# A change to a kernel

A Trainium2 kernel in raw Bass. Each change is traced through the code before it is run; then its result is given, and at the end why.

## The inputs

From the reference program:

~~~python
kernel_name = 'mk_perceiver_d2_seqx_r2_9aad09'
~~~

The reference program's inputs, by name, type and shape:

~~~text
x: float32 [16, 64, 512]
ctx_512: float32 [16, 1601, 256]
L0_xattn_Wq: float32 [512, 512]
L0_xattn_bq: float32 [512]
L0_xattn_Wk: float32 [256, 512]
L0_xattn_bk: float32 [512]
L0_xattn_Wv: float32 [256, 512]
L0_xattn_bv: float32 [512]
L0_xattn_Wo: float32 [512, 512]
L0_xattn_bo: float32 [512]
L0_attn_W_logA: float32 [16, 1, 32]
L0_attn_b_logA: float32 [16, 1]
L0_attn_W_XBC: float32 [16, 160, 32]
L0_attn_b_XBC: float32 [16, 160]
L0_attn_W_gate: float32 [16, 32, 32]
L0_attn_b_gate: float32 [16, 32]
L0_attn_W_out: float32 [512, 512]
L0_attn_b_out: float32 [512]
L0_ffn_router_w: float32 [16, 512]
L0_ffn_router_b: float32 [16]
L0_ffn_w1: float32 [2048, 512]
L0_ffn_b1: float32 [2048]
L0_ffn_w2: float32 [512, 2048]
L0_ffn_b2: float32 [512]
L1_xattn_Wq: float32 [512, 512]
L1_xattn_bq: float32 [512]
L1_xattn_Wk: float32 [256, 512]
L1_xattn_bk: float32 [512]
L1_xattn_Wv: float32 [256, 512]
L1_xattn_bv: float32 [512]
L1_attn_Wq: float32 [512, 64]
L1_attn_Wk: float32 [512, 64]
L1_attn_Wv: float32 [512, 512]
L1_ffn_w_gate: float32 [1536, 512]
L1_ffn_w_up: float32 [1536, 512]
L1_ffn_w_down: float32 [512, 1536]
~~~

## The kernel

This version passes the check below. Parts that the changes do not touch are left out, as marked.

~~~python
from contextlib import ExitStack
import numpy as np
import concourse.bass as bass
from concourse import mybir
F32 = mybir.dt.float32
BF16 = mybir.dt.bfloat16
I16 = mybir.dt.int16
U16 = mybir.dt.uint16
ALU = mybir.AluOpType
ACT = mybir.ActivationFunctionType
AX = mybir.AxisListType.X
P = 128
B, L, D = 16, 64, 512
TOK = B * L
NT = TOK // P
# ... lines 16 to 18 left out
H, DH = 16, D // 16
# ... lines 20 to 24 left out
QW = 401
QUARTERS = [(0, QW)] + [(QW + (QW - 1) * c, QW - 1) for c in range(3)]
NKP = 4 * QW
# ... lines 28 to 38 left out
QMAX = 32767.0
class Kit:
    def __init__(self, nc, d, out):
# ... lines 42 to 45 left out
        self.picks = nc.dram_tensor("head_picks", (P, H * P), BF16, kind="Internal").ap()
# ... lines 47 to 51 left out
    def sb(self, ctx, name, shape, dt=F32):
        return ctx.enter_context(self.nc.sbuf_tensor(name, shape, dt))
    def ps(self, ctx, name, shape, dt=F32):
        return ctx.enter_context(self.nc.psum_tensor(name, shape, dt))
    def sem(self, ctx, name):
        self.used.append(self.nc.alloc_semaphore(name=name))
        return self.used[-1]
# ... lines 59 to 73 left out
class Norm:
    def __init__(self, k, ctx, name, x, ident, banks, xT, loaded=None, xhat=None, split=None, home=None):
        self.split = split
        self.x, self.ident, self.banks, self.xT = x, ident, banks, xT
# ... lines 78 to 100 left out
        before = NT if self.loaded else 0
# ... lines 102 to 150 left out
    def low_on_vector(self, dve):
        for t in range(NT):
            c = slice(t * P, (t + 1) * P)
            dve.wait_ge(self.s_xT, t + 1)
            dve.tensor_tensor(self.split[1][:, :, c], self.xT[:, :, c], self.split[0][:, :, c],
                              ALU.subtract).then_inc(self.s_low, 1)
class SharedNorm(Norm):
# ... lines 158 to 180 left out
    def on_scalar(self, nc, act):
        self.root_on_scalar(nc, act)
        act.wait_ge(self.s_shift, 1)
        for t in range(self.HALF, NT):
            nc.scalar.activation(self.xhat[:, t, :], self.x[:, t, :], ACT.Identity, bias=self.shift[:, t:t + 1],
                                 scale=self.rstd[:, t, :]).then_inc(self.s_hat_act, 1)
# ... lines 187 to 211 left out
NPT = len(PTILES)
NKT = NPT * P
# ... lines 214 to 234 left out
def ring_events(b, p):
    g = RING_BASE[b] + sum(1 for s in PLANS[b][:p] for e in s if e[0] != "pv")
    groups = 0
# ... lines 238 to 246 left out
def cross0_batches(k, ident, tri, low, qT, wk, wv, bk, catT, bvT, wo):
    nc, d = k.nc, k.d
    with ExitStack() as ctx:
# ... lines 250 to 263 left out
        ph_of = [a[:, 0:2 * NKT].bitcast(BF16).rearrange("p (u h n) -> p u h n", u=2, h=2) for a in homes]
# ... lines 265 to 270 left out
        home_x = k.x
# ... lines 272 to 284 left out
        picks = pT[:].rearrange("p u h t n -> p (u h t n)")[:, 0:H * P].rearrange("p (h n) -> p h n", h=H)
# ... lines 286 to 296 left out
        s_pick = k.sem(ctx, "q0_picks_set")
        s_kept = k.sem(ctx, "q0_picks_kept")
# ... lines 299 to 306 left out
        spilled = k.sem(ctx, "x0_q_spilled")
# ... lines 308 to 310 left out
        set_ph = k.sem(ctx, "x0_prob_pad_set")
# ... lines 312 to 325 left out
        inv_done = k.sem(ctx, "x0_inv_done")
        sum_done = k.sem(ctx, "x0_sum_done")
# ... lines 328 to 334 stand in the diff
        PAIRS = NPAIR * B
        LAST = PAIRS - NPAIR
# ... lines 337 to 343 stand in the diff
                if b >= B:
                    return
# ... lines 346 to 349 left out
            def load_queries(b, free):
                if b >= B:
# ... lines 352 to 357 left out
            xv = d["x"].rearrange("(t p) n -> p t n", p=P)
            for n in range(2):
                sp.dma_start(x[:, 4 * n:4 * n + 4, :], xv[:, 4 * n:4 * n + 4, :]).then_inc(s_x[n], 16)
# ... lines 361 to 365 left out
            load_chunk(0, 0, None)
            load_chunk(0, 1, None)
# ... lines 368 to 376 stand in the diff
                             qT[32 * a:32 * a + 32].rearrange("p b h m q -> p b (h m q)")).then_inc(spilled, 16)
            sp.wait_ge(spilled, 64)
            load_queries(0, None)
            load_queries(1, None)
            load_chunk(1, 0, 3)
            load_chunk(1, 1, 4)
# ... lines 383 to 388 stand in the diff
                    u = g % 2
                    sp.wait_ge(ph_done, g + 1)
                    if g >= 2:
                        sp.wait_ge(pv_done, g - 1)
                    ph = ph_of[g >= LAST]
# ... lines 394 to 399 left out
                    if g == LAST - 3:
                        sp.wait_ge(clo_done, 4 * B)
                        sp.dma_start(bo, d["L0_xattn_bo"].partition_broadcast(P)).then_inc(bo_in, 16)
                    if g == LAST + 2:
                        sp.wait_ge(ring_free, OUT + 1)
                        for n in range(2):
# ... lines 406 to 412 stand in the diff
                        load_queries(b + 1, NPAIR * b)
                    if p == 3:
                        load_chunk(b + 2, 1, 4 * b + 8)
                    if p == 6:
                        load_chunk(b + 2, 2, 4 * b + 9)
                    if p == 7:
# ... lines 419 to 425 stand in the diff
            pool.memset(ident[:], 0.0).then_inc(s_const, 1)
            pool.wait_ge(s_const, 1)
# ... lines 428 to 435 left out
            def high_part(b, c, ready):
# ... lines 437 to 439 left out
                pool.tensor_tensor(chi[:, :, QW * c:QW * c + n], stage[:, c % 2, :, 0:n],
                                   zero[:].unsqueeze(2).broadcast_to([P, KC, n]), ALU.add).then_inc(chi_done, 1)
            def low_part(b, c):
                n = QUARTERS[c][1]
                at = slice(QW * c, QW * c + n)
                pool.wait_ge(chi_done, 4 * b + c + 1)
                pool.tensor_tensor(clo[:, :, at], stage[:, c % 2, :, 0:n], chi[:, :, at],
# ... lines 447 to 452 stand in the diff
                pool.affine_select(out=picks, in_=picks, compare_op=ALU.not_equal, fill=1.0, base=-32 * n,
                                   pattern=[[-1, H], [0, P]], channel_multiplier=1).then_inc(s_pick, 1)
# ... lines 455 to 462 left out
            pool.affine_select(out=low[:], in_=low[:], compare_op=ALU.is_ge, fill=FAR, base=0,
                               pattern=[[-1, P]], channel_multiplier=1).then_inc(s_const, 1)
# ... lines 465 to 474 stand in the diff
            splits = {0: [("high", 1, 2)], 1: [("low", 1, 2)], 2: [("high", 1, 3)], 3: [("low", 1, 3)],
                      5: [("high", 2, 0)], 6: [("low", 2, 0)], 7: [("high", 2, 1), ("low", 2, 1)]}
            for b in range(B):
                for p in range(NPAIR):
                    g = NPAIR * b + p
                    for part, ahead, c in splits.get(p, ()):
                        if b + ahead < B:
# ... lines 482 to 490 left out
                    ph = ph_of[g >= LAST]
                    pool.tensor_tensor(ph[:, g % 2, 1, 0:NKP], prob[:, g % 2, :], ph[:, g % 2, 0, 0:NKP],
                                       ALU.subtract).then_inc(pl_done, 1)
# ... lines 494 to 620 left out
        def _(act):
# ... lines 622 to 639 left out
            def high(g):
# ... lines 641 to 643 left out
                elif g == 0:
                    act.wait_ge(set_ph, 4)
                nc.scalar.copy(ph_of[g >= LAST][:, g % 2, 0, 0:NKP], prob[:, g % 2, :]).then_inc(ph_done, 1)
# ... lines 647 to 650 left out
            for b, plan in enumerate(PLANS):
                for p in range(len(plan)):
# ... lines 653 to 655 left out
                    for e, g, vector in ring_events(b, p):
# ... lines 657 to 666 left out
                        if e[0] == "out":
                            act.wait_ge(hi_done, g)
                            act.wait_ge(ring_full, g + 1)
                            nc.scalar.copy(shares_of[e[1] == B - 1], ring[g % RING][:, 4 * L:8 * L]).then_inc(hi_done, 1)
# ... lines 671 to 678 left out
        def _(dve):
# ... lines 680 to 694 left out
            def project_lo(n, par, g):
                kind, c, m = PROJ[n]
                dve.wait_ge(hi_done, g + 1)
                if kind == "K":
                    n0, w = QW * c, QUARTERS[c][1]
                    dve.scalar_tensor_tensor(
                        kT[:, par, 1, m, n0:n0 + w], ring[g % RING][:, 0:w],
                        bk[:, KD * turned(c) + m:KD * turned(c) + m + 1],
                        kT[:, par, 0, m, n0:n0 + w], ALU.add, ALU.subtract).then_inc(ring_free, 1)
                else:
                    kw = PTILES[m][1]
                    dve.tensor_tensor(v[0:kw, par, m, :, 1, :],
                                      ring[g % RING][0:kw, :].rearrange("p (h d) -> p h d", h=H),
                                      v[0:kw, par, m, :, 0, :], ALU.subtract).then_inc(ring_free, 1)
            def inverse(g):
# ... lines 710 to 716 stand in the diff
                                  ALU.add).then_inc(x_done, 1)
                if t < NT - 1:
                    k.tile_stats(dve, home_x, t, (x_done, t + 1))
                else:
                    dve.wait_ge(x_done, NT)
            def summed(g):
                dve.wait_ge(pv_done, g + 1)
                dve.tensor_reduce(sums_of[g >= LAST][:, g % NPAIR, :], pv[:, 0:2 * L].rearrange("p (s q) -> p q s", s=2), AX,
                                  ALU.add).then_inc(sum_done, 1)
            def low_of_last():
# ... lines 727 to 729 left out
                ph = ph_of[1]
                dve.tensor_tensor(ph[:, u, 1, 0:NKP], prob[:, u, :], ph[:, u, 0, 0:NKP],
                                  ALU.subtract).then_inc(pl_last, 1)
            half = ident[:].rearrange("p (h s d) -> p h s d", h=2, s=2)
            norm.on_vector(dve)
            dve.wait_ge(s_ident, 1)
            dve.tensor_tensor(fold[:], half[:, :, 0, :], half[:, :, 1, :], ALU.add).then_inc(fold_set, 1)
# ... lines 737 to 740 left out
            for w, f in ((wk, wkf), (wv, wvf)):
                dve.tensor_tensor(w[:, 1], f, w[:, 0], ALU.subtract).then_inc(s_split, 1)
            dve.wait_ge(s_w, 32)
            dve.wait_ge(set_done, 7)
            for n, (m, c) in enumerate(qgroups):
                dve.wait_ge(s_q, n + 1)
                dve.tensor_scalar(qf[:, n % 2, :], quarter[2 + n % 2], bq[:, m:m + 1], float(DH) ** -0.5,
                                  ALU.add, ALU.mult).then_inc(s_qf, 1)
# ... lines 749 to 753 left out
                dve.tensor_tensor(rows[:, :, 1, :], part, rows[:, :, 0, :], ALU.subtract).then_inc(s_qlo, 1)
# ... lines 755 to 761 left out
            for b, plan in enumerate(PLANS):
                for p in range(len(plan)):
                    pair = NPAIR * b + p
                    if b < B:
                        dve.wait_ge(s_done, pair + 1)
                        dve.tensor_reduce(nmax[:, pair % 2:pair % 2 + 1], scores, mybir.AxisListType.XY, ALU.max,
                                          negate=True).then_inc(max_done, 1)
                    if 3 <= pair < PAIRS + 3:
# ... lines 770 to 777 stand in the diff
                            if vector:
                                project_hi(e[1], 1 - b % 2, g)
                            project_lo(e[1], 1 - b % 2, g)
                        elif e[0] == "out":
                            dve.wait_ge(hi_done, g + 1)
                            dve.tensor_tensor(catT[:, :, L * e[1]:L * e[1] + L],
                                              ring[g % RING][:, 0:4 * L].rearrange("p (n q) -> p n q", n=4),
                                              shares_of[e[1] == B - 1].rearrange("p (n q) -> p n q", n=4), ALU.mult).then_inc(ring_free, 1)
                        elif e[0] in ("tile", "bias"):
# ... lines 787 to 792 left out
                            to, to_add = (kept[t], bo) if t < NT - 1 else (home_x[:, t, :], home_x[:, t, :])
# ... lines 794 to 796 left out
                                w = slice(n, n + D // 2)
                                dve.tensor_tensor(to[:, w], ring[g % RING][:, w], to_add[:, w], ALU.add).then_inc(done, 1)
# ... lines 799 to 806 stand in the diff
NS = 64
XA = P + 4
SETS = (6, 0, 2)
def state_space(k, ident, tri, x):
    nc, d = k.nc, k.d
    with ExitStack() as ctx:
# ... lines 813 to 843 left out
        banks = [two[n // 2][:, 512 * (n % 2):512 * (n % 2) + 512] for n in range(8)]
# ... lines 845 to 886 left out
        def _(pool):
# ... lines 888 to 891 left out
            for i in range(16):
# ... lines 893 to 896 left out
                pool.tensor_tensor(fw_parts[:, u, 0], fw[:, u], zero[:].broadcast_to([P, 1024]), ALU.add).then_inc(s_fhi, 1)
                pool.wait_ge(s_fhi, i + 1)
                pool.tensor_tensor(fw_parts[:, u, 1], fw[:, u], fw_parts[:, u, 0], ALU.subtract).then_inc(s_flo, 1)
# ... lines 900 to 942 left out
        def _(pe):
# ... lines 944 to 965 left out
            for n, (w, g, c) in enumerate(steps):
# ... lines 967 to 971 left out
                for a in range(4):
                    r, half = slice(32 * a, 32 * a + 32), NS * ((a + c) % 2)
# ... lines 974 to 1003 left out
            for n, (t, g) in enumerate(units):
# ... lines 1005 to 1016 left out
                for a in range(4):
                    half = NS * ((a + t // 4) % 2)
# ... lines 1019 to 1034 left out
        def _(act):
# ... lines 1036 to 1051 left out
            for n in range(len(units)):
# ... lines 1053 to 1055 left out
                nc.scalar.activation(dec[:, n % 2], banks[n % 2][:].rearrange("p (a i) -> p a i", a=4), ACT.Exp,
                                     scale=-1.0).then_inc(s_dec, 1)
# ... lines 1058 to 1124 left out
NB, BW = 16, 128
# ... lines 1126 to 1128 left out
def block_ffn(k, ident, x, wqk, bqk):
    nc, d = k.nc, k.d
    with ExitStack() as ctx:
# ... lines 1132 to 1158 left out
        banks = [k.ps(ctx, f"f_bank{n}", [P, 512]) for n in range(8)]
        dq = Dequant(k, ctx, k.sb(ctx, "f_stage", [P, 2, 2048]))
# ... lines 1161 to 1183 left out
        groups = [(blk, c) for c in range(2) for blk in range(NB)]
        SECOND = 10
        AHEAD = 4
        hidden_banks = [banks[n] for n in (3, 4, 5, 7, 2, 6)]
        @block.sync
        def _(sp):
# ... lines 1190 to 1193 left out
            sp.dma_start(sel[:].rearrange("p h n -> p (h n)"), k.picks[0:NB]).then_inc(s_in, 16)
# ... lines 1195 to 1198 left out
            def late_weights():
                sp.wait_ge(s_h, len(groups))
# ... lines 1201 to 1203 left out
            dq.on_sync(sp, dq.EARLY + 6, late_weights)
            sp.wait_ge(s_in, 80)
        @block.gpsimd
        def _(pool):
# ... lines 1208 to 1211 left out
            for n, (blk, c) in enumerate(groups):
                pool.wait_ge(s_hhi, n + 1)
                if n == NB - 4:
# ... lines 1215 to 1224 stand in the diff
                pe.wait_ge(norm.s_xT, t + 1)
                for j in range(KD):
                    last = pe.matmul(banks[2 + 4 * (t // 4)][:, NB * (t % 4):NB * (t % 4) + NB], xT[:, j, t * P:(t + 1) * P], rw[:, j, :],
# ... lines 1228 to 1237 left out
            def hidden(n):
                blk, c = groups[n]
# ... lines 1240 to 1251 left out
            def masks(n):
                blk, c = groups[n]
# ... lines 1254 to 1260 left out
            for n in range(AHEAD - 1):
                hidden(n)
            turned_masks(0)
            hidden(AHEAD - 1)
# ... lines 1265 to 1275 left out
            pe.wait_ge(s_hlo, len(groups))
# ... lines 1277 to 1330 left out
        def _(dve):
# ... lines 1332 to 1335 left out
            dve.tensor_reduce(order[:, 0, :], lower[:], AX, ALU.add).then_inc(s_order, 1)
# ... lines 1337 to 1340 left out
            def softmax(c):
                dve.wait_ge(s_r, c + 1)
                z, p, s = logit[:, tiles(c), :], prob[:, tiles(c), :], stat[:, :, tiles(c)]
                dve.tensor_tensor(z, banks[2 + 4 * c][:, 0:4 * NB].rearrange("p (t n) -> p t n", t=4),
                                  rb[:].unsqueeze(1).broadcast_to([P, 4, NB]), ALU.add).then_inc(s_v[c], 1)
                dve.wait_ge(s_v[c], 1)
                dve.tensor_reduce(s[:, 0], z, AX, ALU.max).then_inc(s_v[c], 1)
                dve.wait_ge(s_v[c], 2)
                dve.tensor_tensor(z, z, wide(s[:, 0]), ALU.subtract).then_inc(s_v[c], 1)
                dve.wait_ge(s_e, c + 1)
                dve.tensor_reduce(s[:, 1], p, AX, ALU.add).then_inc(s_v[c], 1)
                dve.wait_ge(s_v[c], 4)
                dve.reciprocal(s[:, 2], s[:, 1]).then_inc(s_v[c], 1)
                dve.wait_ge(s_v[c], 5)
                dve.tensor_tensor(p, p, wide(s[:, 2]), ALU.mult).then_inc(s_v[c], 1)
            def compared(c):
                p = prob[:, tiles(c), :]
                dve.wait_ge(s_v[c], 6)
                dve.tensor_tensor(beats[:, 0], p.unsqueeze(2).broadcast_to([P, 4, NB, NB]),
                                  p.unsqueeze(3).broadcast_to([P, 4, NB, NB]), ALU.is_ge).then_inc(s_v[c], 1)
            def below(c):
                dve.wait_ge(s_v[c], 7)
                dve.tensor_tensor(beats[:, 1], beats[:, 0], lower[:].unsqueeze(1).broadcast_to([P, 4, NB, NB]),
                                  ALU.mult).then_inc(s_v[c], 1)
            def beaten(c):
                dve.wait_ge(s_v[c], 8)
                dve.tensor_reduce(rank[:, 0, tiles(c), :], beats[:, 1], AX, ALU.add).then_inc(s_v[c], 1)
            def beating(c):
                dve.wait_ge(s_v[c], 8)
                dve.tensor_reduce(rank[:, 1, tiles(c), :], beats[:, 1].rearrange("p t i j -> p t j i"), AX,
                                  ALU.add).then_inc(s_v[c], 1)
            def masked_of(c):
                dve.wait_ge(s_v[c], 10)
                dve.tensor_tensor(rank[:, 2, tiles(c), :], rank[:, 0, tiles(c), :], rank[:, 1, tiles(c), :],
                                  ALU.subtract).then_inc(s_v[c], 1)
                dve.wait_ge(s_v[c], 11)
                dve.wait_ge(s_order, 1)
                dve.scalar_tensor_tensor(mask[:, tiles(c), :], rank[:, 2, tiles(c), :], float(NB - 1 - TOPK),
                                         order[:].broadcast_to([P, 4, NB]), ALU.add, ALU.is_lt).then_inc(s_v[c], 1)
            def turned_mask(c):
                dve.wait_ge(s_mtt, c + 1)
                dve.tensor_scalar(maskT[:, 512 * c:512 * c + 512], banks[c][0:NB, :], -1.0, OFF,
                                  ALU.add, ALU.mult).then_inc(s_mtc, 1)
# ... lines 1384 to 1396 left out
            for n in range(len(groups)):
                if n == SECOND:
                    turned_mask(1)
                if n >= NB and n - NB < NT:
# ... lines 1401 to 1415 stand in the diff
def cross1(k, ident, x, wqk, bqk):
    nc, d = k.nc, k.d
# ... lines 1418 to 1431 left out
        banks = [k.ps(ctx, f"yq_bank{n}", [P, 512]) for n in range(8)]
# ... lines 1433 to 1672 left out
DQ = 64
def self1(k, ident, low, x, wug, wd, w_in):
    nc, d = k.nc, k.d
    with ExitStack() as ctx:
# ... lines 1677 to 1685 left out
        banks = [k.ps(ctx, f"s_bank{n}", [P, 512]) for n in range(8)]
# ... lines 1687 to 1775 left out
        def _(act):
# ... lines 1777 to 1779 left out
            def exps(c):
                act.wait_ge(s_b, c + 1)
                for t in range(HALF * c, HALF * c + HALF):
                    nc.scalar.activation(prob[:, t, :], sc[:, t, :], ACT.Exp, bias=stat[:, 1, t:t + 1],
                                         scale=float(DQ) ** -0.5, accum_out=stat[:, 2, t:t + 1]).then_inc(s_e, 1)
# ... lines 1785 to 1792 left out
        def _(dve):
# ... lines 1794 to 1798 left out
            for c in range(2):
                part = slice(HALF * c, HALF * c + HALF)
                dve.wait_ge(s_s, c + 1)
                dve.tensor_tensor(sc[:, part, :], banks[4 + c][:].rearrange("p (t n) -> p t n", t=HALF),
                                  low[:].unsqueeze(1).broadcast_to([P, HALF, P]), ALU.add).then_inc(s_sc, 1)
                dve.wait_ge(s_sc, c + 1)
                dve.tensor_reduce(stat[:, 0, part], sc[:, part, :], AX, ALU.max).then_inc(s_m, 1)
                dve.wait_ge(s_m, c + 1)
                dve.tensor_scalar(stat[:, 1, part], stat[:, 0, part], -float(DQ) ** -0.5, None, ALU.mult).then_inc(s_b, 1)
# ... lines 1808 to 1812 left out
            dve.reciprocal(stat[:, 3, :], stat[:, 2, :]).then_inc(s_r, 1)
            dve.wait_ge(s_r, 1)
            for t in range(NT):
                dve.wait_ge(s_o, t + 1)
                dve.scalar_tensor_tensor(x[:, t, :], banks[2 + t % 2][:], stat[:, 3, t:t + 1], x[:, t, :],
                                         ALU.mult, ALU.add).then_inc(s_x, 1)
                k.tile_stats(dve, x, t, (s_x, t + 1))
NF = 1536
MF = NF // P
QB = 32
WCOLS = NF * D // P
class Dequant:
    MATRICES = ("L1_ffn_w_up", "L1_ffn_w_gate", "L1_ffn_w_down")
    SLOTS, PARTS = 4, 3
    EARLY = 17
    FIRST = 5
    def __init__(self, k, ctx, stage):
# ... lines 1830 to 1834 left out
        self.scale = k.sb(ctx, "w_scale", [P, self.SLOTS, 2, 512 // QB])
        self.parts = k.sb(ctx, "w_parts", [P, self.PARTS, 2, 512], BF16)
        self.s_in = [k.sem(ctx, f"w_in{n}") for n in range(self.SLOTS)]
        self.s_unit = k.sem(ctx, "w_units")
        self.s_back = k.sem(ctx, "w_scaled")
        self.s_turn = [k.sem(ctx, f"w_turned{n}") for n in range(self.PARTS)]
        self.s_hi = k.sem(ctx, "w_high")
        self.s_lo = k.sem(ctx, "w_low")
        self.s_out = [k.sem(ctx, f"w_out{n}") for n in range(self.PARTS)]
# ... lines 1844 to 1850 left out
        self.count = len(self.pieces)
    def front_at(self, i):
        if i < self.EARLY:
            return self.FIRST + 27 * i // self.EARLY
        return 32 + 20 * (i - self.EARLY) // (self.count - self.EARLY)
    def turn_at(self, i):
        return self.front_at(i) + 2
    def fronts(self, slot):
        return [i for i in range(self.count) if self.front_at(i) == slot]
    def turns(self, slot):
        return [i for i in range(self.count) if self.turn_at(i) == slot]
    def on_sync(self, sp, between, other_loads):
        def load(i):
            if i >= self.SLOTS:
                sp.wait_ge(self.s_lo, i - self.SLOTS + 1)
            sp.dma_start(self.w[:, i % self.SLOTS, :].rearrange("p (o c) -> p o c", o=4),
                         self.pieces[i][0]).then_inc(self.s_in[i % self.SLOTS], 16)
        def turn(i):
            u = i % self.PARTS
            if i >= self.PARTS:
                sp.wait_ge(self.s_out[u], 16 * (i // self.PARTS))
            for h, done in ((0, self.s_hi), (1, self.s_lo)):
                sp.wait_ge(done, i + 1)
                sp.dma_start(self.turned[:, u, h].rearrange("p (o c) -> p o c", o=4), self.parts[:, u, h],
                             transpose=True).then_inc(self.s_turn[u], 16)
        def store(i):
            u = i % self.PARTS
            sp.wait_ge(self.s_turn[u], 32 * (i // self.PARTS + 1))
            sp.dma_start(self.pieces[i][1], self.turned[:, u]).then_inc(self.s_out[u], 16)
        for i in range(self.SLOTS):
            load(i)
        for i in range(self.count):
            turn(i)
            if i + self.SLOTS < self.count:
                load(i + self.SLOTS)
# ... lines 1886 to 1889 left out
        store(self.count - 1)
        for n in range(self.PARTS):
            sp.wait_ge(self.s_out[n], 16 * (self.count // self.PARTS))
    def front_on_vector(self, dve, i):
        w = self.w[:, i % self.SLOTS, :]
# ... lines 1895 to 1902 stand in the diff
        dve.wait_ge(self.s_unit, 6 * i + 2)
        dve.reciprocal(inv, s).then_inc(self.s_unit, 1)
        dve.wait_ge(self.s_unit, 6 * i + 3)
        dve.tensor_tensor(blocks, blocks, inv.unsqueeze(2).broadcast_to([P, 512 // QB, QB]),
                          ALU.mult).then_inc(self.s_unit, 1)
        dve.wait_ge(self.s_unit, 6 * i + 4)
# ... lines 1909 to 1928 stand in the diff
        up = k.sb(ctx, "g_up", [P, MF, TOK])
        gate = k.sb(ctx, "g_gate", [P, MF, TOK])
# ... lines 1931 to 1934 left out
        osplit = wug[:].rearrange("p a b n -> p (a b n)").rearrange("p (h m n) -> p h m n", h=2, m=MF)
        NB_T = 4
        tmp = wug[:, 1].rearrange("p h n -> p (h n)").bitcast(F32)[:, 0:NB_T * TOK].rearrange("p (a n) -> p a n", a=NB_T)
        whole = [a[:].rearrange("p m n -> p (m n)").bitcast(I16).rearrange("p (m n s) -> p m n s", m=MF, s=2)[:, :, :, 0]
                 for a in (up, gate)]
        fraction = tmp.rearrange("p a n -> p (a n)").bitcast(U16).rearrange("p (a n s) -> p a n s", a=NB_T, s=2)[:, :, :, 0]
        amax = k.sb(ctx, "g_amax", [P, 5, 2 * MF])
        peak = k.sb(ctx, "g_peak", [P, 5, 2])
        unit = k.sb(ctx, "g_unit", [P, 5, 4])
        big = k.sb(ctx, "g_round", [P, 1])
        shift = k.sb(ctx, "g_shift", [P, NT])
        banks = [k.ps(ctx, f"g_bank{n}", [P, 512]) for n in range(8)]
# ... lines 1947 to 1949 left out
        s_spread = k.sem(ctx, "g_peak_spread")
        s_peak = k.sem(ctx, "g_peak")
        s_all = k.sem(ctx, "g_peak_all")
        s_unit = k.sem(ctx, "g_unit")
# ... lines 1954 to 1963 left out
        s_am2 = k.sem(ctx, "g_product_absmax")
# ... lines 1965 to 1974 left out
        block = ctx.enter_context(nc.Block())
        groups = [(1, m + a, c) for m in range(0, MF, 2) for c in range(2) for a in range(2)]
# ... lines 1977 to 1985 stand in the diff
            out = k.out.rearrange("(t p) n -> p t n", p=P)
            for t in range(NT):
# ... lines 1988 to 1991 left out
        def _(pool):
            pool.memset(big[:], ROUND).then_inc(s_big, 1)
            pool.wait_ge(s_peak, 1)
            pool.partition_all_reduce(peak[:, 0, 1:2], peak[:, 0, 0:1], P, bass.bass_isa.ReduceOp.max).then_inc(s_all, 1)
        @block.tensor
        def _(pe):
            def spread(n):
                pe.wait_ge(s_peak, n + 1)
                pe.transpose(banks[0][:, P * (n - 1):P * n], peak[:, n, 0:1].broadcast_to([P, P]),
                             ident[:]).then_inc(s_spread, 1)
            k.keep_busy(pe, ident, banks[7], 15)
            for t in range(NT):
                norm.turn_on_tensor(pe, t, (norm.s_hat, t + 1) if t < NT // 2 else (s_hat2, t - NT // 2 + 1))
            pe.wait_ge(norm.s_xT, 1)
            k.keep_busy(pe, ident, banks[0], 18)
            for n, (w, m, c) in enumerate(groups):
                if n in (0, 2):
                    pe.wait_ge(s_xl, NT // 2 if n == 0 else NT)
                if n in (0, half):
# ... lines 2011 to 2017 left out
                                         xs[:, hx, j, 512 * c:512 * c + 512],
                                         start=(i == 0 and j == 0), stop=(i == 2 and j == KD - 1))
# ... lines 2020 to 2027 stand in the diff
            pe.wait_ge(s_unit, 13)
            pe.wait_ge(s_w[2], 16)
            for n, (m, at) in enumerate(HALVES):
                pe.wait_ge(s_ol, n + 1)
                for t in range(at.start // P, at.stop // P):
                    for i, (hh, hw) in enumerate(TERMS):
                        last = pe.matmul(banks[t][:], osplit[:, hh, m, t * P:(t + 1) * P], wd[:, hw, m, :],
                                         start=(m == 0 and i == 0), stop=(m == MF - 1 and i == 2))
                    if m == MF - 1:
                        last.then_inc(s_y, 1)
        @block.scalar
        def _(act):
# ... lines 2040 to 2042 left out
            for t in range(NT // 2, NT):
                nc.scalar.activation(xhat[:, t, :], x[:, t, :], ACT.Identity, bias=shift[:, t:t + 1],
                                     scale=norm.rstd[:, t, :]).then_inc(s_hat2, 1)
            act.wait_ge(s_big, 1)
            act.wait_ge(s_unit, 2)
            for t in range(NT):
                act.wait_ge(norm.s_turned, t + 1)
                nc.scalar.activation(uT[:, :, t * P:(t + 1) * P], banks[t][:].rearrange("p (j n) -> p j n", j=KD),
                                     ACT.Identity, bias=big[:], scale=unit[:, 0, 1:2]).then_inc(norm.s_xT, 1)
            def hidden(n):
                w, m, c = groups[n]
                act.wait_ge(s_ug, n + 1)
                nc.scalar.mul((up, gate)[w][:, m, 512 * c:512 * c + 512], banks[2 + n % NB_G][:],
                              unit[:, 0, 0:1]).then_inc(s_ugc, 1)
            def rounded(dst, src, n, done):
                nc.scalar.activation(dst, src, ACT.Identity, bias=big[:], scale=unit[:, n, 1:2]).then_inc(done, 1)
            def chain(c):
                if c < MF:
# ... lines 2061 to 2063 left out
                if 1 <= c <= MF:
# ... lines 2065 to 2068 left out
                    nc.scalar.activation(tmp[:, i % NB_T, :], whole[1][:, i, :], ACT.Sigmoid,
                                         scale=unit[:, 1, 0:1]).then_inc(s_sg, 1)
# ... lines 2071 to 2074 left out
            for n in range(half):
                hidden(n)
            for m in range(MF):
                hidden(half + 2 * m)
                hidden(half + 2 * m + 1)
                for c in STEPS[m]:
                    chain(c)
            for m in range(AHEAD):
                silu(m)
            act.wait_ge(s_unit, 10)
            for m in range(MF):
                rounded(up[:, m, :], up[:, m, :], 3, s_u1)
                if 1 <= m and AHEAD + m - 1 < MF:
                    silu(AHEAD + m - 1)
# ... lines 2089 to 2091 left out
        @block.vector
        def _(dve):
            def peak_of(n, a):
                dve.tensor_reduce(peak[:, n, 0:1], a, AX, ALU.max).then_inc(s_peak, 1)
            def whole_peak(n):
                dve.wait_ge(s_spread, n)
                dve.tensor_reduce(peak[:, n, 1:2], banks[0][:, P * (n - 1):P * n], AX, ALU.max).then_inc(s_all, 1)
                dve.wait_ge(s_all, n + 1)
            def unit_of(n, count):
                dve.tensor_scalar(unit[:, n, 0:1], peak[:, n, 1:2], 1.0 / QMAX, 1e-12, ALU.mult, ALU.max).then_inc(s_unit, 1)
                dve.wait_ge(s_unit, count)
                dve.reciprocal(unit[:, n, 1:2], unit[:, n, 0:1]).then_inc(s_unit, 1)
            norm.small_on_vector(dve)
            dve.scalar_tensor_tensor(shift[:], norm.meanvar[:, :, 0], -1.0, norm.rstd[:, :, 0], ALU.mult,
                                     ALU.mult).then_inc(s_shift, 1)
            norm.hat_on_vector(dve, range(NT // 2))
            dve.wait_ge(norm.s_hat, NT // 2)
            for n, done in ((0, norm.s_hat), (1, s_hat2)):
                dve.wait_ge(done, NT // 2)
                part = slice(NT // 2 * n, NT // 2 * n + NT // 2)
                dve.tensor_reduce(amax[:, 0, part], xhat[:, part, :], AX, ALU.max,
                                  apply_absolute_value=True).then_inc(s_am2, 1)
            dve.wait_ge(s_am2, 2)
            peak_of(0, amax[:, 0, 0:NT])
            dve.wait_ge(s_all, 1)
            unit_of(0, 1)
            for t in range(NT):
                c = slice(t * P, (t + 1) * P)
                dve.wait_ge(norm.s_xT, t + 1)
                dve.tensor_scalar(xs[:, 0, :, c], uT[:, :, c], ROUND, None, ALU.subtract).then_inc(s_xh, 1)
                dve.wait_ge(s_xh, t + 1)
                dve.scalar_tensor_tensor(xs[:, 1, :, c], uT[:, :, c], ROUND, xs[:, 0, :, c], ALU.subtract,
                                         ALU.subtract).then_inc(s_xl, 1)
            def absmax(n):
                w, m, c = groups[n]
                dve.wait_ge(s_ugc, n + 1)
                dve.tensor_reduce(amax[:, 3 - 2 * w, 2 * m + c:2 * m + c + 1], (up, gate)[w][:, m, 512 * c:512 * c + 512],
                                  AX, ALU.max, apply_absolute_value=True).then_inc(s_am, 1)
            for n in range(half):
                absmax(n)
            dve.wait_ge(s_am, half)
            peak_of(1, amax[:, 1, :])
            absmax(half)
            whole_peak(1)
            unit_of(1, 3)
            def chain(c):
                if 2 <= c <= MF + 1:
# ... lines 2139 to 2143 left out
                    dve.tensor_tensor(gate[:, i, :], fraction[:, i % NB_T, :], whole[1][:, i, :],
                                      ALU.mult).then_inc(s_gs, 1)
                if c >= 3:
                    i = c - 3
                    dve.wait_ge(s_gs, i + 1)
                    dve.tensor_reduce(amax[:, 2, i:i + 1], gate[:, i, :], AX, ALU.max,
                                      apply_absolute_value=True).then_inc(s_am2, 1)
            for m in range(MF):
# ... lines 2152 to 2176 stand in the diff
            dve.tensor_tensor(unit[:, 3, 2:3], unit[:, 2, 0:1], unit[:, 3, 0:1], ALU.mult).then_inc(s_unit, 1)
            dve.wait_ge(s_unit, 11)
            dve.tensor_scalar(unit[:, 3, 3:4], unit[:, 3, 2:3], 1.0 / QMAX, None, ALU.mult).then_inc(s_unit, 1)
            def out_peak(m):
                dve.tensor_reduce(amax[:, 4, m:m + 1], gate[:, m, :], AX, ALU.max,
                                  apply_absolute_value=True).then_inc(s_am3, 1)
            for m in range(MF):
                dve.wait_ge(s_h1, m + 1)
                dve.wait_ge(s_u1, m + 1)
                dve.tensor_tensor(gate[:, m, :], whole[1][:, m, :], whole[0][:, m, :], ALU.mult).then_inc(s_h2, 1)
                dve.wait_ge(s_h2, m + 1)
                out_peak(m)
            dve.wait_ge(s_am3, MF)
            peak_of(4, amax[:, 4, 0:MF])
            whole_peak(4)
            dve.wait_ge(s_unit, 12)
            dve.tensor_scalar(unit[:, 4, 0:1], peak[:, 4, 1:2], unit[:, 3, 3:4], 1e-12, ALU.mult,
                              ALU.max).then_inc(s_unit, 1)
            dve.wait_ge(s_unit, 13)
            dve.reciprocal(unit[:, 4, 2:3], unit[:, 4, 0:1]).then_inc(s_unit, 1)
            dve.wait_ge(s_unit, 14)
            dve.tensor_tensor(unit[:, 4, 1:2], unit[:, 4, 2:3], unit[:, 3, 2:3], ALU.mult).then_inc(s_unit, 1)
            for n, (m, at) in enumerate(HALVES):
                dve.wait_ge(s_o1, n + 1)
                dve.tensor_scalar(osplit[:, 0, m, at], gate[:, m, at], ROUND, None, ALU.subtract).then_inc(s_oh, 1)
                dve.wait_ge(s_oh, n + 1)
                dve.scalar_tensor_tensor(osplit[:, 1, m, at], gate[:, m, at], ROUND, osplit[:, 0, m, at],
                                         ALU.subtract, ALU.subtract).then_inc(s_ol, 1)
            for t in range(NT):
                dve.wait_ge(s_y, t + 1)
                dve.scalar_tensor_tensor(x[:, t, :], banks[t][:], unit[:, 4, 0:1], x[:, t, :], ALU.mult,
                                         ALU.add).then_inc(s_x, 1)
def cross0(k, ident, tri, low, x):
    d = k.d
    with ExitStack() as c0:
        catT = k.sb(c0, "catT", [P, 4, TOK])
        bvT = k.sb(c0, "bvT", [P, 4])
        qT = x[:].rearrange("p t n -> p (t n)").bitcast(BF16).rearrange("p (b h m q) -> p b h m q", b=B, h=2, m=KD)
# ... lines 2215 to 2268 left out
    ctx = i["ctx_512"]
# ... lines 2270 to 2313 left out
~~~

## The check

Each version is built for the chip and then run in the instruction-level simulator with its race detector on. The run must end, and the outputs must be finite and agree with the reference within bounds. A version can fail by a data race, a semaphore race, a deadlock, NaN or inf, wrong values, a read of memory that it has not written, or a refusal by the build. The simulator fills memory that was never written with NaN and refuses most reads of bytes that still belong to an earlier tile. The race detector takes semaphore waits and drains, with what follows from them, as order. Queue order serves between TensorE's matmuls and transposes, except in the row-tile case below; on another engine it does not order a compute instruction's write after an earlier compute instruction's read, whatever the distance. It also counts as data races, when nothing orders them, two engines on one PSUM bank and 32-partition quadrant, reads included; two matmuls from different row tiles of one tiling mode into one bank and quadrant; and two Pool instructions in which different Q7 cores both read or both write the same 16 partitions, the cores being counted from each operand's start partition. A wait on an engine's compute instruction covers its earlier compute instructions. Most reads of SBUF or PSUM bytes last written under another tensor's name are refused, padding included.

## Change 1, to the kernel above

~~~diff
--- before.py
+++ after.py
@@ -328,7 +328,7 @@
         fold_set = k.sem(ctx, "x0_fold_set")
         wo_in = k.sem(ctx, "x0_wo_in")
         bo_in = k.sem(ctx, "o0_bo_in")
-        x_in = k.sem(ctx, "o0_x_in")
+        x_in = [k.sem(ctx, f"o0_x_in{n}") for n in range(2)]
         x_done = k.sem(ctx, "o0_x_done")
         block = ctx.enter_context(nc.Block())
         ctxT = d["ctxT"].rearrange("b (j p) n -> p b j n", p=P)
@@ -337,7 +337,8 @@
         OUTS = [next(g for e, g, _ in ring_events(b + 1, 2) if e[0] == "out") for b in range(B)]
         OUT = OUTS[B - 2]
         BIAS = next(g for e, g, _ in ring_events(B - 1, 0) if e[0] == "bias")
-        X_BEHIND = {2: (0,), 3: (1, 2), 4: (3,), 5: (4, 5), 6: (6, 7)}
+        X_BEHIND = {2: (0,), 3: (1, 2), 4: (3,), 5: (4, 5), 7: (6, 7)}
+        X_EARLY = 6
         @block.sync
         def _(sp):
             def load_chunk(b, c, ready):
@@ -368,9 +369,6 @@
             sp.dma_start(bvT[:], d["L0_xattn_bv"]).then_inc(bv_in, 16)
             load_chunk(0, 2, 1)
             load_chunk(0, 3, 2)
-            sp.wait_ge(s_pick, 4)
-            sp.dma_start(k.picks, picks.rearrange("p h n -> p (h n)")).then_inc(s_kept, 16)
-            sp.wait_ge(s_kept, 16)
             sp.wait_ge(s_qlo, len(qgroups))
             for a in range(4):
                 sp.dma_start(k.queries[:, :, 512 * a:512 * a + 512].rearrange("b p n -> p b n"),
@@ -383,6 +381,9 @@
             load_chunk(1, 2, 5)
             load_chunk(1, 3, 6)
             sp.dma_start(wo[:], d["L0_xattn_Wo"].rearrange("t p n -> p t n")).then_inc(wo_in, 16)
+            sp.wait_ge(s_pick, 4)
+            sp.dma_start(k.picks, picks.rearrange("p h n -> p (h n)")).then_inc(s_kept, 16)
+            sp.wait_ge(s_kept, 16)
             for b in range(B):
                 for p in range(NPAIR):
                     g = NPAIR * b + p
@@ -406,7 +407,7 @@
                             sp.wait_ge(th_in[n], 16 * (LAST // 2))
                             sp.wait_ge(tl_in[n], 16 * (LAST // 2))
                     for t in X_BEHIND.get(g - LAST, ()):
-                        sp.dma_start(home_x[:, t, :], xv[:, t, :]).then_inc(x_in, 16)
+                        sp.dma_start(home_x[:, t, :], xv[:, t, :]).then_inc(x_in[t >= X_EARLY], 16)
                     if p == 1:
                         load_chunk(b + 2, 0, 4 * b + 7)
                     if p == 2 and b:
@@ -419,7 +420,8 @@
                         load_chunk(b + 2, 3, 4 * b + 10)
             sp.wait_ge(wo_in, 16)
             sp.wait_ge(bo_in, 16)
-            sp.wait_ge(x_in, 16 * NT)
+            sp.wait_ge(x_in[0], 16 * X_EARLY)
+            sp.wait_ge(x_in[1], 16 * (NT - X_EARLY))
             sp.wait_ge(bv_in, 16)
         @block.gpsimd
         def _(pool):
@@ -447,6 +449,10 @@
                                    ALU.subtract).then_inc(clo_done, 1)
             for c in range(4):
                 low_part(0, c)
+            pool.wait_ge(spilled, 64)
+            for u in range(2):
+                for h in range(2):
+                    pool.memset(ph_of[0][:, u, h, NKP:NKT], 0.0).then_inc(set_ph, 1)
             pool.memset(picks, 0.0).then_inc(s_pick, 1)
             for n in range(3):
                 pool.wait_ge(s_pick, n + 1)
@@ -465,10 +471,6 @@
             pool.wait_ge(s_const, 6)
             pool.affine_select(out=low[:, 0:L], in_=low[:, 0:L], compare_op=ALU.is_ge, fill=FAR, base=L - 1,
                                pattern=[[0, L]], channel_multiplier=-1).then_inc(s_const, 1)
-            pool.wait_ge(spilled, 64)
-            for u in range(2):
-                for h in range(2):
-                    pool.memset(ph_of[0][:, u, h, NKP:NKT], 0.0).then_inc(set_ph, 1)
             for c in range(2):
                 high_part(1, c, ring_number(0, LAST_USE[c]) + 1)
                 low_part(1, c)
@@ -710,7 +712,7 @@
                 dve.wait_ge(exp_done, g + 1)
                 dve.reciprocal(rinv[:, g % NINV:g % NINV + 1], rsum[:, g % NINV:g % NINV + 1]).then_inc(inv_done, 1)
             def residual(t):
-                dve.wait_ge(x_in, 16 * NT)
+                dve.wait_ge(x_in[t >= X_EARLY], 16 * (X_EARLY if t < X_EARLY else NT - X_EARLY))
                 if t < NT - 1:
                     dve.wait_ge(ring_free, next(g for e, g, _ in ring_events(B - 1, t + 1) if e[0] == "tile") + 1)
                 dve.tensor_tensor(home_x[:, t, :], home_x[:, t, :], kept[t] if t < NT - 1 else bo,
@@ -770,8 +772,8 @@
                         summed(pair - 3)
                     if b == B and p == 0:
                         low_of_last()
-                    if b == B and p < 2:
-                        for t in ((0, 1, 2, 3), (4, 5))[p]:
+                    if b == B and p < 3:
+                        for t in ((0, 1, 2), (3,), (4,))[p]:
                             residual(t)
                     for e, g, vector in ring_events(b, p):
                         if e[0] == "proj":
@@ -799,8 +801,8 @@
                     if b < B:
                         inverse(pair)
                     if b == B and p == 2:
-                        residual(NT - 2)
-                        residual(NT - 1)
+                        for t in range(5, NT):
+                            residual(t)
             k.tile_stats(dve, home_x, NT - 1, (ring_free, RING_BASE[B + 1]))
 def load_x_again(k, sp, x, s_in):
     sp.dma_start(x[:], k.d["x"].rearrange("(t p) n -> p t n", p=P)).then_inc(s_in, 16)
@@ -1215,10 +1217,11 @@
                     pool.wait_ge(s_v[1], 10)
                 pool.tensor_tensor(h[:, 1, blk, 512 * c:512 * c + 512], masked[:, n % MASKED, :],
                                    h[:, 0, blk, 512 * c:512 * c + 512], ALU.subtract).then_inc(s_hlo, 1)
-                for i in dq.fronts(n):
-                    dq.multiply_on_gpsimd(pool, i)
-            for i in range(dq.EARLY, dq.count):
-                dq.multiply_on_gpsimd(pool, i)
+                for i in dq.turns(n):
+                    dq.low_on_gpsimd(pool, i)
+            for i in range(dq.count):
+                if dq.turn_at(i) >= len(groups):
+                    dq.low_on_gpsimd(pool, i)
         @block.tensor
         def _(pe):
             def routed(t):
@@ -1401,15 +1404,11 @@
                     dve.tensor_tensor(x[:, n - NB, :], x[:, n - NB, :], b2[:], ALU.add).then_inc(s_xo, 1)
                 for i in dq.fronts(n):
                     dq.front_on_vector(dve, i)
-                for i in dq.turns(n):
-                    dq.low_on_vector(dve, i)
             dve.wait_ge(s_xo, NT)
             for t in range(NT):
                 for slot in range(len(groups) + 3 * t, len(groups) + 3 * t + 3):
                     for i in dq.fronts(slot):
                         dq.front_on_vector(dve, i)
-                    for i in dq.turns(slot):
-                        dq.low_on_vector(dve, i)
                 dve.wait_ge(s_y, t + 1)
                 dve.tensor_tensor(x[:, t, :], x[:, t, :], banks[t % 2][:], ALU.add).then_inc(s_out, 1)
                 k.tile_stats(dve, x, t, (s_out, t + 1))
@@ -1895,8 +1894,6 @@
         blocks = w.rearrange("p (b n) -> p b n", n=QB)
         s, inv = self.scale[:, i % self.SLOTS, 0], self.scale[:, i % self.SLOTS, 1]
         dve.wait_ge(self.s_in[i % self.SLOTS], 16 * (i // self.SLOTS + 1))
-        if i >= self.SLOTS:
-            dve.wait_ge(self.s_back, i - self.SLOTS + 1)
         dve.tensor_reduce(s, blocks, AX, ALU.max, apply_absolute_value=True).then_inc(self.s_unit, 1)
         dve.wait_ge(self.s_unit, 6 * i + 1)
         dve.tensor_scalar(s, s, 1.0 / 7.0, 1e-12, ALU.mult, ALU.max).then_inc(self.s_unit, 1)
@@ -1909,20 +1906,18 @@
         dve.tensor_scalar(w, w, ROUND, None, ALU.add).then_inc(self.s_unit, 1)
         dve.wait_ge(self.s_unit, 6 * i + 5)
         dve.tensor_scalar(w, w, ROUND, 7.0, ALU.subtract, ALU.min).then_inc(self.s_unit, 1)
-    def multiply_on_gpsimd(self, pool, i):
-        blocks = self.w[:, i % self.SLOTS, :].rearrange("p (b n) -> p b n", n=QB)
-        pool.wait_ge(self.s_unit, 6 * i + 6)
-        pool.tensor_tensor(blocks, blocks, self.scale[:, i % self.SLOTS, 0].unsqueeze(2).broadcast_to([P, 512 // QB, QB]),
-                           ALU.mult).then_inc(self.s_back, 1)
+        dve.wait_ge(self.s_unit, 6 * i + 6)
+        dve.tensor_tensor(blocks, blocks, s.unsqueeze(2).broadcast_to([P, 512 // QB, QB]),
+                          ALU.mult).then_inc(self.s_back, 1)
     def high_on_scalar(self, act, i):
         act.wait_ge(self.s_back, i + 1)
         if i >= self.PARTS:
             act.wait_ge(self.s_turn[i % self.PARTS], 32 * (i // self.PARTS))
         self.nc.scalar.copy(self.parts[:, i % self.PARTS, 0, :], self.w[:, i % self.SLOTS, :]).then_inc(self.s_hi, 1)
-    def low_on_vector(self, dve, i):
-        dve.wait_ge(self.s_hi, i + 1)
-        dve.tensor_tensor(self.parts[:, i % self.PARTS, 1, :], self.w[:, i % self.SLOTS, :],
-                          self.parts[:, i % self.PARTS, 0, :], ALU.subtract).then_inc(self.s_lo, 1)
+    def low_on_gpsimd(self, pool, i):
+        pool.wait_ge(self.s_hi, i + 1)
+        pool.tensor_tensor(self.parts[:, i % self.PARTS, 1, :], self.w[:, i % self.SLOTS, :],
+                           self.parts[:, i % self.PARTS, 0, :], ALU.subtract).then_inc(self.s_lo, 1)
 def quant_ffn(k, ident, x, wug, wd, s_w):
     nc, d = k.nc, k.d
     with ExitStack() as ctx:
@@ -1977,9 +1972,8 @@
         groups += [(0, m, c) for m in range(MF) for c in range(2)]
         half = len(groups) // 2
         NB_G = 6
-        FIRST = MF - 1
-        AHEAD = 3
-        STEPS = [range((MF + 3) * m // FIRST, (MF + 3) * (m + 1) // FIRST) if m < FIRST else () for m in range(MF)]
+        AHEAD = 1
+        STEPS = [range((MF + 3) * m // MF, (MF + 3) * (m + 1) // MF) for m in range(MF)]
         HALVES = [(0, slice(0, 512)), (0, slice(512, TOK))] + [(m, slice(0, TOK)) for m in range(1, MF)]
         @block.sync
         def _(sp):
@@ -2020,8 +2014,7 @@
                 last.then_inc(s_ug, 1)
                 if n == half:
                     spread(1)
-                if n == half + 2 * FIRST:
-                    spread(2)
+            spread(2)
             spread(3)
             spread(4)
             k.keep_busy(pe, ident, banks[1], 12)
@@ -2152,25 +2145,23 @@
                 for n in (half + 2 * m, half + 2 * m + 1):
                     if n > half:
                         absmax(n)
-                    if n == half + 2 * FIRST:
-                        whole_peak(2)
-                        dve.wait_ge(s_unit, 4)
-                        dve.tensor_scalar(unit[:, 2, 2:3], peak[:, 2, 1:2], unit[:, 1, 0:1], 2.0 ** -16 / QMAX,
-                                          ALU.mult, ALU.mult).then_inc(s_unit, 1)
-                        dve.wait_ge(s_unit, 5)
-                        dve.tensor_scalar(unit[:, 2, 0:1], unit[:, 2, 2:3], 1e-12, None, ALU.max).then_inc(s_unit, 1)
-                        dve.wait_ge(s_unit, 6)
-                        dve.reciprocal(unit[:, 2, 3:4], unit[:, 2, 0:1]).then_inc(s_unit, 1)
-                        dve.wait_ge(s_unit, 7)
-                        dve.tensor_scalar(unit[:, 2, 1:2], unit[:, 2, 3:4], unit[:, 1, 0:1], 2.0 ** -16,
-                                          ALU.mult, ALU.mult).then_inc(s_unit, 1)
                 for c in STEPS[m]:
                     chain(c)
-                if m == FIRST - 1:
-                    dve.wait_ge(s_am2, 2 + MF)
-                    peak_of(2, amax[:, 2, 0:MF])
+            dve.wait_ge(s_am2, 2 + MF)
+            peak_of(2, amax[:, 2, 0:MF])
             dve.wait_ge(s_am, len(groups))
             peak_of(3, amax[:, 3, :])
+            whole_peak(2)
+            dve.wait_ge(s_unit, 4)
+            dve.tensor_scalar(unit[:, 2, 2:3], peak[:, 2, 1:2], unit[:, 1, 0:1], 2.0 ** -16 / QMAX,
+                              ALU.mult, ALU.mult).then_inc(s_unit, 1)
+            dve.wait_ge(s_unit, 5)
+            dve.tensor_scalar(unit[:, 2, 0:1], unit[:, 2, 2:3], 1e-12, None, ALU.max).then_inc(s_unit, 1)
+            dve.wait_ge(s_unit, 6)
+            dve.reciprocal(unit[:, 2, 3:4], unit[:, 2, 0:1]).then_inc(s_unit, 1)
+            dve.wait_ge(s_unit, 7)
+            dve.tensor_scalar(unit[:, 2, 1:2], unit[:, 2, 3:4], unit[:, 1, 0:1], 2.0 ** -16,
+                              ALU.mult, ALU.mult).then_inc(s_unit, 1)
             whole_peak(3)
             unit_of(3, 9)
             dve.wait_ge(s_unit, 10)
~~~

### Trace

1. Hunks in diff order.
- x_in becomes two semaphores, tiles 0-5 and 6-7. X_BEHIND moves tiles 6, 7 from 6 to 7.
- Sync queue: the store of picks (s_pick, s_kept) moves behind the loads of batch 1 and wo.
- Pool: the set_ph memsets, behind spilled, move ahead of the picks memset.
- residual: split waits; placement 0,1,2 / 3 / 4 / 5-7.
- block_ffn: the low part goes from the vector queue to Pool, and the scale multiply from Pool to the vector queue (s_back, s_lo); the front's s_back wait goes.
- quant_ffn: FIRST goes, AHEAD is 1, STEPS is respread, spread(2) comes after the group loop, whole_peak(2) with its units comes after peak_of(3). These touch banks[0], s_peak, s_spread, s_unit.

2. x_in. With `X_BEHIND = {2: (0,), 3: (1, 2), 4: (3,), 5: (4, 5), 7: (6, 7)}`, six DMAs raise x_in[0] to 96 and two raise x_in[1] to 32. Both residual waits ask for the full total of their semaphore, so no partial completion count passes. PAIRS - LAST is NPAIR and the code tests `p == 7`, so g = LAST + 7 exists. Residual order is 0,1,2, then 3, then 4, then 5,6,7; x_done stays in tile order for `(x_done, t + 1)`.

3. Could residual(5..7) stall the sync queue? At b == B, p == 2, summed(PAIRS - 1) comes first and needs pv_done PAIRS, that is the transposes of the last pair. The DMAs of tiles 6, 7 follow on the sync queue at that same g and wait on nothing the vector queue does later. For residual(0) at p == 0 the DMAs up to tile 5 are needed, at g = LAST + 5; there sync asks ph_done and `pv_done, g - 1`, and low_of_last precedes residual. No cycle appears in the printed lines.

4. picks. Bytes are a view of pT, written by Pool and stored by sync. Does anything overwrite pT before the store? The transposes of the pair loop are issued by the sync queue after `sp.wait_ge(s_kept, 16)`, which still precedes `for b in range(B)`. The wait `s_pick, 4` sits behind load_chunk(1, 3, 6). Pool does the picks before high_part(1, 0), hence before any split of batch 1. That order holds.

5. Pool now waits `spilled, 64` before picks and before the s_const work. spilled follows `s_qlo` on the sync queue, which no longer waits s_pick, so the direct cycle spilled/s_pick is avoided. The query path also waits `dve.wait_ge(set_done, 7)`; the producers of set_done, and lines 455 to 462, are left out, so a cycle there cannot be judged.

6. Dequant, the removed `dve.wait_ge(self.s_back, i - self.SLOTS + 1)`. For i = 4 the reduce rewrites scale slot 0, which multiply 0 read on the same engine; queue order does not serve. What orders it is s_in: load(4) waits s_lo 1, Pool's low(0) waits s_hi 1, the copy waits `s_back, i + 1` = 1. So s_in[0] = 32 follows multiply 0. For i = 35: load(35) waits s_lo 32, which follows s_back 32. The chain closes it.

7. The multiply waits `s_unit, 6 * i + 6`; the front gives six increments (reduce, scale, reciprocal, multiply, round, subtract), so w is complete. low on Pool overwrites parts[u, 1]: for i = 3 the copy waits `s_turn[0]` at 32, both transposes of piece 0, before s_hi 4. Operands are SBUF only, start at partition 0 and are plain tensor_tensor, legal on Pool, which the Trainium skill says cannot touch PSUM.

8. Coverage of low: i = 0 has front slot 5, turn 7; i = 15 has 28 and 30; i = 16 has 30 and 32. With 32 groups, pieces 0-15 go in the loop and `turn_at(i) >= len(groups)` takes 16 onward, in order. Four pieces span about six slots against a lag of two, so load(i) finds low(i - 4) earlier. Where the scalar queue calls the high copy is left out.

9. quant_ffn counts. STEPS over 12 trips: m = 0 gives range(0, 1), m = 6 gives range(7, 8), m = 11 gives range(13, 15), covering 0..14. s_unit runs 1, 2 (unit 0), 3, 4 (unit 1), 5 to 8 (unit 2), 9, 10 (unit 3); `unit_of(3, 9)` agrees. AHEAD = 1: silu(0) first, then silu(m) for m = 1..11. All twelve occur.

10. banks[0] in quant_ffn. PE: `pe.wait_ge(s_peak, n + 1)`, then a transpose into `banks[0][:, P * (n - 1):P * n]`. Vector: `dve.wait_ge(s_spread, n)`, then tensor_reduce of the same columns. Bank 0 is one [P, 512] fp32 tile, 2 KiB per partition, one bank over all four quadrants. Can spread(3) write while whole_peak(2) reads?

11. Vector queue after the change: peak_of(2) raises s_peak to 3; `peak_of(3, amax[:, 3, :])` raises it to 4; only then `whole_peak(2)` reads columns 128:256. PE: spread(2) waits 3, writes 128:256, raises s_spread to 2; spread(3) waits 4 and writes 256:384. The 4 is given by an instruction ahead of the whole_peak(2) read, so nothing makes spread(3) wait for that read. In the other direction the read waits only s_spread 2, which spread(2) gives alone. Neither access is ordered with the other.

12. Do the disjoint columns help? No: the Trainium skill's PSUM page says a TensorE write and a VectorE read in one bank and quadrant collide even at different addresses, and the check counts this as a data race. Previously whole_peak(2) ran inside the group loop, and s_peak 4 came from a peak_of(3) after it and after `s_unit` waits that covered it; that order went with the move. spread(4) needs s_peak 5, after whole_peak(3), so it is not affected. spread(1) against whole_peak(1) is likewise ordered before s_peak 3.

13. Weighing: the x_in, picks and Dequant moves close on printed waits; the spilled wait rests partly on unseen set_done lines. The pair spread(3) / whole_peak(2) on banks[0] is unordered on every schedule. The forecast is a data race by PSUM bank conflict in quant_ffn.

Verdict before the run: it fails with a data race (chance of passing: 9 in 100).

### Result

The version failed with a data race.

~~~text
PsumBankConflict: PSUM bank conflict (core 0): DVE READ(g_bank0) and the earlier PE WRITE(g_bank0) both use PSUM bank 0, partitions 0-31, and nothing orders them: the earlier instruction is PE instruction #12433 and engine DVE is only synchronized with PE instructions through #12432.
Prior Instruction I-22401 :  PE Matmult wait:S[g_peak]>=4 out=[dt.float32@g_bank0_set+256:[[512, 128], [1, 128]]] in=[dt.float32@ident_set:[[128, 128], [1, 128]], dt.float32@g_peak_set+6:[[10, 128], [0, 128]]] start_tensor_calc=True stop_tensor_calc=True is_transpose=True tile_size=(128, 128) tile_position=(0, 0)  update:S[g_peak_spread]++1
Current Instruction I-23179 : DVE TensorReduce wait:S[g_peak_spread]>=2 out=[dt.float32@g_peak_set+5:[[10, 128], [1, 1]]] in=[dt.float32@g_bank0_set+128:[[512, 128], [1, 128]]] op=AluOpType.max axis=AxisListType.X  update:S[g_peak_all]++1
~~~

## Trying a fix

Step 11 found it. The PE write at g_bank0+256 is `spread(3)`, waiting g_peak 4; the DVE read at +128 is `whole_peak(2)`, waiting g_peak_spread 2. That count covers PE through #12432, not #12433. The early `peak_of(3)` supplies the 4, so it must follow the read.

~~~diff
--- before.py
+++ after.py
@@ -2150,7 +2150,7 @@
             dve.wait_ge(s_am2, 2 + MF)
             peak_of(2, amax[:, 2, 0:MF])
+            whole_peak(2)
             dve.wait_ge(s_am, len(groups))
             peak_of(3, amax[:, 3, :])
-            whole_peak(2)
             dve.wait_ge(s_unit, 4)
             dve.tensor_scalar(unit[:, 2, 2:3], peak[:, 2, 1:2], unit[:, 1, 0:1], 2.0 ** -16 / QMAX,
~~~

`whole_peak(2)` needs only s_spread 2, given after s_peak 3, so no cycle arises. The reduce that raises s_peak to 4 now follows the bank read, and `spread(3)` waits for it. The counts of s_peak, s_all and s_unit stay the same, and `spread(4)` still follows `whole_peak(3)`. What remains is a later fault hidden by this one, in left-out chain or silu lines with the new STEPS and AHEAD. Chance of passing: 88 in 100.

The patched version passed the check.

The run confirms that raising s_peak to 4 after the `whole_peak(2)` read orders `spread(3)` behind it, and it showed no further fault; the patched version was not run on a chip. This cures the fault. It gives up `spread(3)` running before that read; AHEAD, STEPS and both moves stay. `spread(4)` already waits for an s_peak raised after `whole_peak(3)`, so no other place needs mending.

## Why change 1 failed

The deciding rule is in the check and in the Trainium skill's PSUM page: two engines on one bank and 32-partition quadrant conflict even at disjoint columns. Before the change, `whole_peak(2)`, with its closing `dve.wait_ge(s_all, n + 1)`, stood inside the group loop, ahead of `peak_of(3)`. By that page a chip would be harmed whenever the two accesses overlap: PSUM_COLLISION, status 1004 and wrong data in the read.

The trace in hindsight. The forecast was right. Steps 10 to 12 decided it, and the patched version bears them out.

Step 8's "Four pieces span about six slots" is false as a general count: the rate 27/17 gives about 6.4 slots only for the first 17 pieces. From EARLY on it is 20 slots over count - 17 pieces, about 4.2 if count is 36, which is likely but follows from left-out lines. The lag of two still fits.

Step 5's "before the s_const work" is too wide: `pool.memset(ident[:], 0.0).then_inc(s_const, 1)` stands at the head of the Pool queue, before the spilled wait. Step 5 rested on the unseen set_done lines, and step 8 on the unseen scalar queue. The patched version keeps both moves and passed, so the doubt about a cycle through spilled is settled for the simulator.

To carry over. When a PSUM read is moved later on its engine, check whether the semaphore that releases the next write to that bank is now raised before the read completes; disjoint columns of one bank do not separate a TensorE write from a VectorE read.
